# A change to a kernel

A Trainium2 kernel in Tile for eight cores. Each change is traced through the code before it is run; then its result is given, and at the end why.

## The inputs

From the reference program:

~~~python
kernel_name = 'mk_seq_preln_d1_jaxref_r4_785af5'
~~~

The reference program's inputs, by name, type and shape, before any split over the cores:

~~~text
L0_attn_x: bfloat16 [32, 512, 256]
L0_attn_Wq: bfloat16 [256, 256]
L0_attn_Wk: bfloat16 [256, 256]
L0_attn_Wv: bfloat16 [256, 256]
L0_attn_Wu: bfloat16 [256, 256]
L0_attn_bu: bfloat16 [256]
L0_ffn_W_r: bfloat16 [256, 256]
L0_ffn_W_k: bfloat16 [256, 256]
L0_ffn_W_v: bfloat16 [256, 256]
L0_ffn_mu_r: bfloat16 [256]
L0_ffn_mu_k: bfloat16 [256]
~~~

## The kernel

This version passes the check below.

~~~python
import numpy as np
from concourse import bass, mybir
BF = mybir.dt.bfloat16
F32 = mybir.dt.float32
ACT = mybir.ActivationFunctionType
ALU = mybir.AluOpType
NB = 4
T = 512
C = 256
NCORES = 8
ND = 2
RC_MAX = 1e25
RC_MIN = 1e-30
def input_shard_spec():
    return {"L0_attn_x": (("core_a", "core_b", "hbm"), None, None)}
def _np_bf16(a):
    return a.astype(mybir.dt.np(BF))
def kernel(tc, ins, outs):
    nc = tc.nc
    x_d = ins["L0_attn_x"]
    out_d = outs[0]
    half = 128
    theta = (1.0 / 10000.0 ** (np.arange(half, dtype=np.float32) / np.float32(half))).astype(np.float32)
    ang = theta[:, None] * np.arange(T, dtype=np.float32)[None, :]
    cs_np = np.stack([np.cos(ang), np.sin(ang)], axis=1).astype(np.float32)
    cs_d = nc.inline_tensor(_np_bf16(cs_np.reshape(128, 2 * T)), name="rope_cs")
    id_d = nc.inline_tensor(_np_bf16(np.eye(128, dtype=np.float32)), name="ident")
    aug_d = nc.inline_tensor(_np_bf16(np.stack([np.zeros((4, 4 * T)), np.ones((4, 4 * T))]).astype(np.float32)), name="aug")
    ET = mybir.EngineType
    from contextlib import ExitStack
    with ExitStack() as es:
        const = es.enter_context(tc.tile_pool(name="const", bufs=1))
        wk = es.enter_context(tc.tile_pool(name="wk", bufs=2))
        wk4 = es.enter_context(tc.tile_pool(name="wk4", bufs=5))
        wkp = es.enter_context(tc.tile_pool(name="wkp", bufs=10))
        ps_s = es.enter_context(tc.tile_pool(name="ps_s", bufs=3, space=bass.MemoryType.PSUM))
        ps_av = es.enter_context(tc.tile_pool(name="ps_av", bufs=1, space=bass.MemoryType.PSUM))
        ps_m = es.enter_context(tc.tile_pool(name="ps_m", bufs=1, space=bass.MemoryType.PSUM))
        every = const.tile([128, 2 * NB - 2, NCORES, 2 * C], BF, name="every")
        evl = [const.tile([128, NCORES, C + (2 if i == 2 else 0)], BF, name=f"evl{i}") for i in range(4)]
        main = es.enter_context(ExitStack())
        cc_ = main.enter_context(tc.collective(replica_groups=[list(range(8))],
                                               shared_outs=[every[:]] + [e[:] for e in evl], sems=2 * NB + 2))
        engines = {ET.PE, ET.Activation, ET.DVE, ET.Pool, ET.SP}
        main.enter_context(tc.manual_schedule(engines=engines))
        def mt(shape, dt, name):
            return ps_m.tile(shape, dt, tag="m", name=name)
        def st_(shape, dt, name):
            return ps_s.tile(shape, dt, tag="s", name=name)
        xt = [const.tile([128, 4, C], BF, name=f"x{b}") for b in range(NB)]
        ident = const.tile([128, 128], BF, name="identb")
        cs = const.tile([128, 2, T], BF, name="cs")
        def load_x(b, t0, t1, eng):
            eng.dma_start(out=xt[b][:, t0:t1, :],
                              in_=x_d[b, 128 * t0:128 * t1].rearrange("(a p) c -> p a c", p=128))
        def load_w(name, perm, eng):
            w = const.tile([128, 2, C], BF, name="w_" + name)
            src = ins[name]
            pat = "(p a) c -> p a c" if perm else "(a p) c -> p a c"
            eng.dma_start(out=w[:], in_=src[:, :].rearrange(pat, a=2))
            return w
        load_x(0, 0, 2, nc.sync)
        w_q = load_w("L0_attn_Wq", True, nc.scalar)
        load_x(0, 2, 4, nc.sync)
        nc.scalar.dma_start(out=ident[:], in_=id_d[:, :])
        nc.sync.dma_start(out=cs[:].rearrange("p a t -> p (a t)"), in_=cs_d[:, :])
        w_k = load_w("L0_attn_Wk", True, nc.scalar)
        w_v = load_w("L0_attn_Wv", False, nc.scalar)
        load_x(1, 0, 4, nc.sync)
        late = {}
        for key, name in (("r", "L0_ffn_W_r"), ("u", "L0_attn_Wu"), ("k", "L0_ffn_W_k"), ("v", "L0_ffn_W_v")):
            late[key] = load_w(name, False, nc.sync)
        mhalf = const.tile([128, 4], F32, name="mhalf")
        nc.gpsimd.memset(mhalf[:], -0.5)
        mu = const.tile([128, 2, 2], F32, name="mu")
        bu = const.tile([128, C], F32, name="bu")
        bub = const.tile([128, C], BF, name="bub")
        avg = const.tile([128, 128], BF, name="avg")
        qk = [const.tile([128, 4, 2, T], BF, name=f"qk{i}") for i in range(2)]
        va = [const.tile([128, 4, 16, 17], BF, name=f"va{i}") for i in range(2)]
        nc.vector.memset(qk[0][:].rearrange("p a b t -> p (a b t)").bitcast(F32), 0.0)
        nc.gpsimd.memset(va[0][:, :, :, 16:17], 1.0)
        def late_loads():
            for b in range(2, NB):
                load_x(b, 0, 4, nc.sync)
            nc.gpsimd.dma_start(out=mu[:, 0, :], in_=ins["L0_ffn_mu_r"][:].rearrange("(a p) -> p a", p=128))
            nc.gpsimd.dma_start(out=mu[:, 1, :], in_=ins["L0_ffn_mu_k"][:].rearrange("(a p) -> p a", p=128))
            nc.gpsimd.dma_start(out=bu[:], in_=ins["L0_attn_bu"][:].unsqueeze(0).broadcast_to([128, C]))
            nc.gpsimd.memset(qk[1][:].rearrange("p a b t -> p (a b t)").bitcast(F32), 0.0)
            nc.gpsimd.memset(va[1][:, :, :, 16:17], 1.0)
            nc.gpsimd.memset(avg[:], 1.0 / 128)
            nc.gpsimd.tensor_copy(bub[:], bu[:])
        def transpose_w(w, p):
            for cc in range(2):
                for dd in range(2):
                    nc.tensor.transpose(p[:, cc, dd * 128:(dd + 1) * 128], w[:, dd, cc * 128:(cc + 1) * 128], ident[:])
        def wt_tile(name):
            return const.tile([128, 2, C], BF, name="wt_" + name)
        ffw = {}
        def ffn_u():
            p = mt([128, 2, C], BF, "pw")
            transpose_w(late["u"], p)
            ffw["u"] = wt_tile("u")
            nc.vector.tensor_copy(ffw["u"][:], p[:])
        def ffn_plain(key):
            p = mt([128, 2, C], BF, "pw")
            transpose_w(late[key], p)
            ffw[key] = wt_tile("f" + key)
            nc.vector.tensor_copy(ffw[key][:], p[:])
        def fold_mu(key, i):
            a, bb = (w_q, w_k) if i == 0 else (w_v, late["u"])
            nc.gpsimd.tensor_tensor(out=a[:], in0=ffw[key][:], in1=mu[:, i, :].unsqueeze(2).broadcast_to([128, 2, C]), op=ALU.mult)
            nc.gpsimd.tensor_tensor(out=bb[:], in0=ffw[key][:], in1=a[:], op=ALU.subtract)
            ffw[key + "a"], ffw[key + "b"] = a, bb
        def ffn_v():
            p = mt([128, 2, C], BF, "pw")
            transpose_w(late["v"], p)
            ffw["v"] = wt_tile("v2")
            nc.vector.tensor_scalar_mul(ffw["v"][:], p[:], 0.5)
        def ln_stats(src, n):
            st = wk4.tile([128, n, 6], F32, tag=f"st{n}", name="st")
            mv = wk4.tile([128, n, 2], F32, tag=f"mv{n}", name="mv")
            rs = wk4.tile([128, n], F32, tag=f"rs{n}", name="rs")
            for i in range(n):
                nc.vector.bn_stats(out=st[:, i, :], in_=src[:, i, :])
            for i in range(n):
                nc.vector.bn_aggr(out=mv[:, i, :], in_=st[:, i, :])
            nc.vector.tensor_scalar(out=rs[:], in0=mv[:, :, 1], scalar1=1e-5, scalar2=None, op0=ALU.add)
            nc.gpsimd.tensor_tensor(out=rs[:], in0=rs[:], in1=mhalf[:, :n], op=ALU.pow)
            return mv, rs
        def ln_apply(src, n, out, mv, rs):
            for i in range(n):
                nc.vector.tensor_scalar(out=out[:, i, :], in0=src[:, i, :], scalar1=mv[:, i, 0:1],
                                        scalar2=rs[:, i:i + 1], op0=ALU.subtract, op1=ALU.mult)
        rcs = const.tile([128, 4 * NB, 2, 8, 1], F32, name="rcs")
        state = {}
        xnT = [None] * NB
        xb = [None] * NB
        def pre_stats(b, h):
            state[("mv", h)] = ln_stats(xt[b][:, 2 * h:2 * h + 2, :], 2)
        def pre_apply(b):
            xn = wk.tile([128, 4, C], BF, tag="xn", name="xn")
            state["xn"] = xn
            for h in range(2):
                ln_apply(xt[b][:, 2 * h:2 * h + 2, :], 2, xn[:, 2 * h:2 * h + 2, :], *state[("mv", h)])
        def pre_xb(b, t0):
            if t0 == 0:
                xb[b] = wk.tile([128, 4, C], F32, tag="xb", name="xb")
            for t in range(t0, t0 + 2):
                nc.gpsimd.tensor_tensor(out=xb[b][:, t, :], in0=xt[b][:, t, :], in1=bu[:], op=ALU.add)
        def pre_xnT(b):
            xn = state["xn"]
            p = mt([128, 2, T], BF, "pxt")
            for cc in range(2):
                for t in range(4):
                    nc.tensor.transpose(p[:, cc, t * 128:(t + 1) * 128], xn[:, t, cc * 128:(cc + 1) * 128], ident[:])
            xnT[b] = wk.tile([128, 2, T], BF, tag="xnT", name="xnT")
            nc.vector.tensor_copy(xnT[b][:], p[:])
        def proj(b, w_i, e, p, t0, t1):
            wt = (wt_q, wt_k)[w_i]
            wtv = wt[:].rearrange("p a (e d) -> p a e d", e=2)
            for cc in range(2):
                nc.tensor.matmul(p, lhsT=wtv[:, cc, e, :], rhs=xnT[b][:, cc, t0:t1], start=(cc == 0), stop=(cc == 1))
        def pre_proj(b, w_i, e):
            if e == 0:
                state[("tt", w_i)] = wk.tile([128, 4, T], BF, tag="ropet", name="ropet")
            p = mt([128, T], F32, "pqk")
            proj(b, w_i, e, p[:], 0, T)
            eo = wk.tile([128, T], BF, tag="eo", name="eo")
            nc.vector.tensor_copy(eo[:], p[:])
            state[("eo", w_i, e)] = eo
        def pre_cs(w_i, e, eng):
            eng.tensor_tensor(out=state[("tt", w_i)][:, 2 * e:2 * e + 2, :],
                              in0=state[("eo", w_i, e)][:].unsqueeze(1).broadcast_to([128, 2, T]), in1=cs[:], op=ALU.mult)
        def rope(b, w0, w1, eng_re, eng_im, tt, t0, t1, tag, q2=None):
            n = t1 - t0
            pool = wk if tag == "f" else const
            re = pool.tile([128, w1 - w0, n], BF, tag="re" + tag, name="re")
            im = pool.tile([128, w1 - w0, n], BF, tag="im" + tag, name="im")
            eng_re.tensor_tensor(out=re[:], in0=tt[:, :, 0, :], in1=tt[:, :, 3, :], op=ALU.subtract)
            eng_im.tensor_tensor(out=im[:], in0=tt[:, :, 1, :], in1=tt[:, :, 2, :], op=ALU.add)
            for g in range(4):
                for r, (t_, q_) in enumerate(((re, nc.sync), (im, q2 or nc.sync))):
                    q_.dma_start(out=qk[b % 2][r:128:4, g, w0:w1, t0:t1], in_=t_[32 * g:32 * g + 32, :, :])
        def pre_v(b, tp, p=None, eng=None):
            if p is None:
                p = mt([128, 2, C], F32, "pv")
            for t in range(2):
                tok = (2 * tp + t) * 128
                for cc in range(2):
                    nc.tensor.matmul(p[:, t, :], lhsT=xnT[b][:, cc, tok:tok + 128], rhs=wt_v[:, cc, :],
                                     start=(cc == 0), stop=(cc == 1))
            if eng is None:
                nc.vector.tensor_copy(va[b % 2][:, 2 * tp:2 * tp + 2, :, 0:16],
                                      p[:].rearrange("p t (h d) -> p t h d", d=16))
            else:
                nc.scalar.copy(va[b % 2][:, 2 * tp:2 * tp + 2, :, 0:16],
                               p[:].rearrange("p t (h d) -> p t h d", d=16))
        x2T = [None] * NB
        def post_at(u):
            at = state[("attn", u)]
            p = mt([128, 2, 256], BF, "pat")
            for cc in range(2):
                for t in range(2):
                    nc.tensor.transpose(p[:, cc, t * 128:(t + 1) * 128], at[:, t, cc * 128:(cc + 1) * 128], ident[:])
            atT = wk.tile([128, 2, 256], BF, tag="atT", name="atT")
            nc.vector.tensor_copy(atT[:], p[:])
            state[("atT", u)] = atT
        def post_wu(u):
            b, qh = divmod(u, 2)
            atT = state[("atT", u)]
            p2 = mt([128, 2, C], F32, "pwu")
            for t in range(2):
                for cc in range(2):
                    nc.tensor.matmul(p2[:, t, :], lhsT=atT[:, cc, t * 128:(t + 1) * 128], rhs=ffw["u"][:, cc, :],
                                     start=(cc == 0), stop=(cc == 1))
            x1 = wk.tile([128, 2, C], F32, tag="x1", name="x1")
            nc.vector.tensor_tensor(out=x1[:], in0=p2[:], in1=xb[b][:, 2 * qh:2 * qh + 2, :], op=ALU.add)
            state[("x1", u)] = x1
        def post_stats(u):
            state["mv2"] = ln_stats(state[("x1", u)], 2)
        def post_apply(u):
            x2n = wk.tile([128, 2, C], BF, tag="x2n", name="x2n")
            ln_apply(state[("x1", u)], 2, x2n, *state["mv2"])
            state["x2n"] = x2n
        def post_x2T(u):
            b, qh = divmod(u, 2)
            x2n = state["x2n"]
            p = mt([128, 2, 256], BF, "px2")
            for cc in range(2):
                for t in range(2):
                    nc.tensor.transpose(p[:, cc, t * 128:(t + 1) * 128], x2n[:, t, cc * 128:(cc + 1) * 128], ident[:])
            if qh == 0:
                x2T[b] = wk.tile([128, 2, 2 + T], BF, tag="x2T", name="x2T")
                nc.vector.memset(x2T[b][:, :, 0:2], 0.0)
            o = 2 + 256 * qh
            xx = x2T[b]
            nc.vector.tensor_copy(xx[:, :, o:o + 256], p[:])
            dx = wk.tile([128, 2, 256], BF, tag="dx", name="dx")
            xp = xx[:, :, o - 1:o + 255]
            nc.vector.tensor_tensor(out=dx[:], in0=xx[:, :, o:o + 256], in1=xp, op=ALU.subtract)
            xk = wk.tile([128, 2, 256], BF, tag="xk", name="xk")
            xr = wk.tile([128, 2, 256], BF, tag="xr", name="xr")
            state[("xk", u)], state[("xr", u)] = xk, xr
            state["dx"] = dx
        def post_mix(u, eng_r):
            b, qh = divmod(u, 2)
            o = 2 + 256 * qh
            xp, dx, xk, xr = x2T[b][:, :, o - 1:o + 255], state["dx"], state[("xk", u)], state[("xr", u)]
            for cc in range(2):
                nc.vector.scalar_tensor_tensor(out=xk[:, cc, :], in0=dx[:, cc, :], scalar=mu[:, 1, cc:cc + 1],
                                               in1=xp[:, cc, :], op0=ALU.mult, op1=ALU.add)
            if eng_r is None:
                return
            if eng_r is nc.vector:
                for cc in range(2):
                    nc.vector.scalar_tensor_tensor(out=xr[:, cc, :], in0=dx[:, cc, :], scalar=mu[:, 0, cc:cc + 1],
                                                   in1=xp[:, cc, :], op0=ALU.mult, op1=ALU.add)
                return
            nc.gpsimd.tensor_tensor(out=xr[:], in0=dx[:], in1=mu[:, 0, :].unsqueeze(2).broadcast_to([128, 2, 256]),
                                    op=ALU.mult)
            nc.gpsimd.tensor_tensor(out=xr[:], in0=xr[:], in1=xp, op=ALU.add)
        def post_k(u):
            xk = state[("xk", u)]
            p = mt([128, 2, 256], F32, "pk")
            for f in range(2):
                for cc in range(2):
                    nc.tensor.matmul(p[:, f, :], lhsT=ffw["k"][:, cc, f * 128:(f + 1) * 128],
                                     rhs=xk[:, cc, :], start=(cc == 0), stop=(cc == 1))
            ks = wk.tile([128, 2, 256], BF, tag="ks", name="ks")
            rk = wk.tile([128, 2, 256], BF, tag="rk", name="rk")
            nc.vector.tensor_scalar_max(rk[:], p[:], 0.0)
            nc.vector.tensor_tensor(out=ks[:], in0=rk[:], in1=rk[:], op=ALU.mult)
            state[("ks", u)] = ks
        def post_r(u):
            xr = state[("xr", u)]
            p2 = mt([128, 2, C], F32, "pr")
            for t in range(2):
                for cc in range(2):
                    nc.tensor.matmul(p2[:, t, :], lhsT=xr[:, cc, 128 * t:128 * t + 128], rhs=ffw["r"][:, cc, :],
                                     start=(cc == 0), stop=(cc == 1))
            state["zr"] = p2
        def post_tanh(u):
            th = wk.tile([128, 2, C], F32, tag="th", name="th")
            nc.scalar.activation(th[:], state["zr"][:], ACT.Tanh, scale=0.5)
            state[("th", u)] = th
        def post_v2(u, y_eng=nc.gpsimd):
            b, qh = divmod(u, 2)
            ks, th, x1 = state[("ks", u)], state[("th", u)], state[("x1", u)]
            p = mt([128, 2, C], F32, "pv2")
            for t in range(2):
                for f in range(2):
                    nc.tensor.matmul(p[:, t, :], lhsT=ks[:, f, t * 128:(t + 1) * 128], rhs=ffw["v"][:, f, :],
                                     start=(f == 0), stop=(f == 1))
            o = wk.tile([128, 2, C], F32, tag="o", name="o")
            nc.vector.scalar_tensor_tensor(out=o[:], in0=th[:], scalar=1.0, in1=p[:], op0=ALU.add, op1=ALU.mult)
            y = wk.tile([128, 2 * C], BF, tag="y", name="y")
            (y_eng or nc.vector).tensor_tensor(out=y[:], in0=o[:].rearrange("p a c -> p (a c)"),
                                    in1=x1[:].rearrange("p a c -> p (a c)"), op=ALU.add)
            if y_eng is None:
                return y
            cc_.remote_dma_broadcast_einops(every[:, u], y[:], remote_sem=cc_.sems[u], repeat="R p f -> S p R f")
        def store(u):
            b, qh = divmod(u, 2)
            cc_.wait_inc(cc_.sems[u], 16, acquire=[every[:, u]])
            store_rows(u)
        def store_rows(u):
            b, qh = divmod(u, 2)
            for t in range(2):
                o0 = qh * 256 + t * 128
                nc.sync.dma_start(
                    out=out_d[:, o0:o0 + 128, :].rearrange("(r b) p c -> b p r c", b=NB)[b],
                    in_=every[:, u, :, t * C:(t + 1) * C])
        NSLOT = 8 * 2 * NB
        order = [(g, kp) for g in range(4) for kp in range(2)]
        order0 = [(g, kp) for kp in range(2) for g in range(4)]
        def gk(k):
            return order0[k] if k < 8 and not state.get("redo") else order[k % 8]
        s_tiles = {}
        p_tiles = {}
        LAST = NSLOT - 16
        def split(k):
            return k >= LAST and not state.get("redo")
        def emit_S(k):
            u, i = divmod(k, 8)
            b, qh = divmod(u, 2)
            g, kp = gk(k)
            if split(k):
                sub, g = divmod(k - LAST, 4)
                q0 = sub * 128
                tl = [st_([128, 2, 4, 128], F32, "s") for _ in range(2)]
                for kc in range(4):
                    for j in range(4):
                        nc.tensor.matmul(tl[j // 2][:, j % 2, kc, :],
                                         lhsT=qk[b % 2][32 * j:32 * j + 32, g, 1, kc * 128:(kc + 1) * 128],
                                         rhs=qk[b % 2][32 * j:32 * j + 32, g, 0, q0:q0 + 128],
                                         start=(kc == 0), stop=(kc == 3), skip_group_check=True)
                s_tiles[k] = tl
                return
            tl = [st_([128, 2, 2, 256], F32, "s") for _ in range(2)]
            for kl in range(2):
                for j in range(4):
                    kc = 2 * kp + kl
                    nc.tensor.matmul(tl[j // 2][:, j % 2, kl, :],
                                     lhsT=qk[b % 2][32 * j:32 * j + 32, g, 1, kc * 128:(kc + 1) * 128],
                                     rhs=qk[b % 2][32 * j:32 * j + 32, g, 0, qh * 256:(qh + 1) * 256],
                                     start=(kl == 0), stop=(kl == 1), skip_group_check=True)
            s_tiles[k] = tl
        def emit_exp(k, h):
            p = wkp.tile([128, 2, 2, 256], BF, tag="p", name="p")
            if split(k):
                p = p[:].rearrange("p j a q -> p j (a q)").rearrange("p j (c q) -> p j c q", c=4)
                nc.scalar.activation(p, s_tiles[k][h][:], ACT.Exp, scale=0.25)
            else:
                nc.scalar.activation(p[:], s_tiles[k][h][:], ACT.Exp, scale=0.25)
            p_tiles[(k, h)] = p
        def emit_AV(k, hh):
            u, i = divmod(k, 8)
            b, qh = divmod(u, 2)
            g, kp = gk(k)
            if split(k):
                sub, g = divmod(k - LAST, 4)
                if g % 2 == 0 and hh == 0:
                    full = state["avf"] = ps_av.tile([128, 512], F32, tag="av", name="av")
                    state["av"] = full[:, 0:136].rearrange("p (h d) -> p h d", d=17)
                    if g == 0:
                        state[("attn7", sub)] = wk.tile([128, C], BF, tag="attn", name="attn7")
                av = state["av"]
                p = p_tiles.pop((k, hh))
                for jj in range(2):
                    j = 2 * hh + jj
                    for kc in range(4):
                        nc.tensor.matmul(av[:, 4 * (g % 2) + j, :], lhsT=p[:, jj, kc, :], rhs=va[b % 2][:, kc, 4 * g + j, :],
                                         start=(g % 2, j, kc) == (0, 0, 0), stop=(g % 2, j, kc) == (1, 3, 3),
                                         skip_group_check=True)
                if (g % 2, hh) == (1, 1):
                    rc = rcs[:, 2 * u + g // 2, sub % 2]
                    nc.vector.reciprocal(rc, av[:, :, 16:17])
                    hb = (g // 2) * 128
                    nc.vector.tensor_tensor(
                        out=state[("attn7", sub)][:, hb:hb + 128].rearrange("p (h d) -> p h d", d=16),
                        in0=av[:, :, 0:16], in1=rc.broadcast_to([128, 8, 16]), op=ALU.mult)
                return
            if (g % 2, kp, hh) == (0, 0, 0):
                full = state["avf"] = ps_av.tile([128, 512], F32, tag="av", name="av")
                state["av"] = full[:, 0:272].rearrange("p (t h d) -> p t h d", t=2, d=17)
                if g == 0:
                    state[("attn", u)] = wk.tile([128, 2, C], BF, tag="attn", name="attn")
            av = state["av"]
            p = p_tiles.pop((k, hh))
            for jj in range(2):
                j = 2 * hh + jj
                for kl in range(2):
                    for t in range(2):
                        first = (g % 2, kp, j, kl, t) == (0, 0, 0, 0, 0)
                        last = (g % 2, kp, j, kl, t) == (1, 1, 3, 1, 1)
                        nc.tensor.matmul(av[:, t, 4 * (g % 2) + j, :], lhsT=p[:, jj, kl, t * 128:(t + 1) * 128],
                                         rhs=va[b % 2][:, 2 * kp + kl, 4 * g + j, :], start=first, stop=last,
                                         skip_group_check=True)
            if (g % 2, kp, hh) == (1, 1, 1):
                rc = rcs[:, 2 * u + g // 2]
                nc.vector.reciprocal(rc, av[:, :, :, 16:17])
                hb = (g // 2) * 128
                nc.vector.tensor_tensor(
                    out=state[("attn", u)][:, :, hb:hb + 128].rearrange("p t (h d) -> p t h d", d=16),
                    in0=av[:, :, :, 0:16], in1=rc.broadcast_to([128, 2, 8, 16]), op=ALU.mult)
        def keep_clock(n):
            for _ in range(n):
                nc.tensor.matmul(state["avf"][:, 272:512], lhsT=ident[:], rhs=wt_q[:, 0, 0:240], start=False, stop=False,
                                 skip_group_check=True)
        av_plan = {k: [(k - 1, 0), (k - 1, 1)] for k in range(1, NSLOT + 1)}
        for k, src in ((3, ()), (4, ()), (5, (4,)), (6, (5,)), (7, (2, 3)), (8, (6, 7))):
            av_plan[k] = [(i, h) for i in src for h in range(2)]
        B7 = NB - 1
        def tt_(shape, dt, name):
            return wk.tile(shape, dt, tag=name, name=name)
        def l_at(t, ccs, eng):
            if ("atT7", t) not in state:
                state[("atT7", t)] = tt_([128, 2, 128], BF, "atT")
            p = mt([128, len(ccs), 128], BF, "pat")
            for i, cc in enumerate(ccs):
                nc.tensor.transpose(p[:, i, :], state[("attn7", t)][:, cc * 128:(cc + 1) * 128], ident[:])
            eng(state[("atT7", t)][:, ccs[0]:ccs[-1] + 1, :], p[:])
        def l_wu(t):
            p = mt([128, C], F32, "pwu")
            for cc in range(2):
                nc.tensor.matmul(p[:], lhsT=state[("atT7", t)][:, cc, :], rhs=ffw["u"][:, cc, :], start=(cc == 0), stop=(cc == 1))
            x1 = state[("x17", t)] = const.tile([128, 1, C], F32, name=f"x1q{t}")
            nc.vector.tensor_tensor(out=x1[:, 0, :], in0=p[:], in1=xb[B7][:, t, :], op=ALU.add)
        def l_stats(t):
            state[("ln7", t)] = ln_stats(state[("x17", t)], 1)
        def tail_wu(t, cc):
            if cc == 0:
                pw = state["pw7"] = st_([128, C], F32, "pwu")
                nc.tensor.matmul(pw[:], lhsT=ident[:], rhs=xt[B7][:, t, :], start=True, stop=False)
                nc.tensor.matmul(pw[:], lhsT=avg[:], rhs=bub[:], start=False, stop=False)
            nc.tensor.matmul(state["pw7"][:], lhsT=state[("atT7", t)][:, cc, :], rhs=ffw["u"][:, cc, :], start=False, stop=(cc == 1))
        def tail_stats(t):
            x1 = state[("x17", t)] = const.tile([128, 1, C], F32, name=f"x1q{t}")
            state[("ln7", t)] = ln_stats(state["pw7"][:].unsqueeze(1), 1)
            nc.scalar.copy(x1[:, 0, :], state["pw7"][:])
        def l_apply(t):
            x2n = state[("x2n7", t)] = tt_([128, 1, C], BF, "x2n")
            ln_apply(state[("x17", t)], 1, x2n, *state[("ln7", t)])
        def l_x2T(t, eng, alloc=mt):
            p = alloc([128, 2, 128], BF, "px2")
            for cc in range(2):
                nc.tensor.transpose(p[:, cc, :], state[("x2n7", t)][:, 0, cc * 128:(cc + 1) * 128], ident[:])
            ot = 2 + 128 * t
            if t == 0:
                x2T[B7] = wk.tile([128, 2, 2 + T], BF, tag="x2T", name="x2T")
                nc.vector.memset(x2T[B7][:, :, 0:2], 0.0)
            eng(x2T[B7][:, :, ot:ot + 128], p[:])
        def l_mix(t):
            ot = 2 + 128 * t
            xx = x2T[B7]
            dx = tt_([128, 2, 128], BF, "dx")
            xp = xx[:, :, ot - 1:ot + 127]
            nc.vector.tensor_tensor(out=dx[:], in0=xx[:, :, ot:ot + 128], in1=xp, op=ALU.subtract)
            xk = state[("xk7", t)] = tt_([128, 2, 128], BF, "xk")
            for cc in range(2):
                nc.vector.scalar_tensor_tensor(out=xk[:, cc, :], in0=dx[:, cc, :], scalar=mu[:, 1, cc:cc + 1],
                                               in1=xp[:, cc, :], op0=ALU.mult, op1=ALU.add)
            xr = state[("xr7", t)] = tt_([128, 2, 128], BF, "xr")
            nc.gpsimd.tensor_tensor(out=xr[:], in0=dx[:], in1=mu[:, 0, :].unsqueeze(2).broadcast_to([128, 2, 128]), op=ALU.mult)
            nc.gpsimd.tensor_tensor(out=xr[:], in0=xr[:], in1=xp, op=ALU.add)
        def l_km(t, alloc):
            p = alloc([128, C], F32, "pk7")
            for f in range(2):
                for cc in range(2):
                    nc.tensor.matmul(p[:, f * 128:(f + 1) * 128], lhsT=ffw["k"][:, cc, f * 128:(f + 1) * 128],
                                     rhs=state[("xk7", t)][:, cc, :], start=(cc == 0), stop=(cc == 1))
            rk = state[("rk7", t)] = tt_([128, 2, 128], BF, "rk")
            nc.vector.tensor_scalar_max(rk[:].rearrange("p a c -> p (a c)"), p[:], 0.0)
            l_sq(t)
        def l_rm(t, alloc):
            p = state[("zr7", t)] = alloc([128, C], F32, "pr7")
            for cc in range(2):
                nc.tensor.matmul(p[:], lhsT=state[("xr7", t)][:, cc, :], rhs=ffw["r"][:, cc, :], start=(cc == 0), stop=(cc == 1))
        def l_k(t, alloc=mt, tail=False):
            ot = 2 + 128 * t
            p = alloc([128, C], F32, "pk7")
            for f in range(2):
                for i, (w, sh) in enumerate((("ka", 0), ("kb", 1))):
                    for cc in range(2):
                        nc.tensor.matmul(p[:, f * 128:(f + 1) * 128], lhsT=ffw[w][:, cc, f * 128:(f + 1) * 128],
                                         rhs=x2T[B7][:, cc, ot - sh:ot - sh + 128], start=(i + cc == 0), stop=(i + cc == 2))
            rk = state[("rk7", t)] = tt_([128, 2, 128], BF, "rk")
            if tail:
                nc.scalar.activation(rk[:].rearrange("p a c -> p (a c)"), p[:], ACT.Relu)
            else:
                nc.vector.tensor_scalar_max(rk[:].rearrange("p a c -> p (a c)"), p[:], 0.0)
                l_sq(t)
        def l_sq(t):
            ks = state[("ks7", t)] = tt_([128, 2, 128], BF, "ks")
            nc.vector.tensor_tensor(out=ks[:], in0=state[("rk7", t)][:], in1=state[("rk7", t)][:], op=ALU.mult)
        def l_r(t, alloc=mt):
            ot = 2 + 128 * t
            p = state[("zr7", t)] = alloc([128, C], F32, "pr7")
            for i, (w, sh) in enumerate((("ra", 0), ("rb", 1))):
                for cc in range(2):
                    nc.tensor.matmul(p[:], lhsT=x2T[B7][:, cc, ot - sh:ot - sh + 128], rhs=ffw[w][:, cc, :],
                                     start=(i + cc == 0), stop=(i + cc == 2))
        def l_tanh(t):
            th = state[("th7", t)] = tt_([128, C], F32, "th")
            nc.scalar.activation(th[:], state[("zr7", t)][:], ACT.Tanh, scale=0.5)
        yl = [None] * 4
        def l_v2(t, y_eng, alloc=mt):
            l_pv(t, alloc)
            l_y(t, y_eng)
        def l_pv(t, alloc):
            pv2 = alloc([128, C], F32, "pv2")
            for f in range(2):
                nc.tensor.matmul(pv2[:], lhsT=state[("ks7", t)][:, f, :], rhs=ffw["v"][:, f, :], start=(f == 0), stop=(f == 1))
            state[("pv7", t)] = pv2
        def l_y(t, y_eng):
            pv2 = state[("pv7", t)]
            oo = tt_([128, C], F32, "o")
            nc.vector.scalar_tensor_tensor(out=oo[:], in0=state[("th7", t)][:], scalar=1.0, in1=pv2[:], op0=ALU.add, op1=ALU.mult)
            if yl[t] is None:
                yl[t] = tt_([128, C], BF, "y")
            state[("y7", t)] = y_eng.tensor_tensor(out=yl[t][:, 0:C], in0=oo[:], in1=state[("x17", t)][:, 0, :], op=ALU.add)
            cc_.remote_dma_broadcast_einops(evl[t][:], yl[t][:], remote_sem=cc_.sems[2 * NB - 2 + t], repeat="R p f -> S p R f")
        def l_store(t):
            cc_.wait_inc(cc_.sems[2 * NB - 2 + t], 16, acquire=[evl[t][:]])
            return store_last(t)
        def store_last(t):
            return nc.sync.dma_start(out=out_d[:, t * 128:(t + 1) * 128, :].rearrange("(r b) p c -> b p r c", b=NB)[B7],
                                     in_=evl[t][:, :, 0:C])
        lim = const.tile([128, 4], F32, name="lim")
        def range_limits(i0, i1, c):
            rcf = rcs[:, i0:i1].rearrange("p u t h o -> p (u t h o)")
            nc.vector.tensor_reduce(out=lim[:, c:c + 1], in_=rcf, axis=mybir.AxisListType.X, op=ALU.max)
            nc.vector.tensor_reduce(out=lim[:, c + 1:c + 2], in_=rcf, axis=mybir.AxisListType.X, op=ALU.min)
        def range_flag():
            over = tt_([128, 1], F32, "over")
            flag = tt_([128, 1], BF, "flag")
            hi = tt_([128, 1], F32, "lhi")
            lo = tt_([128, 1], F32, "llo")
            nc.vector.tensor_tensor(out=hi[:], in0=lim[:, 0:1], in1=lim[:, 2:3], op=ALU.max)
            nc.vector.tensor_tensor(out=lo[:], in0=lim[:, 1:2], in1=lim[:, 3:4], op=ALU.min)
            nc.vector.tensor_scalar(out=over[:], in0=hi[:], scalar1=RC_MAX, scalar2=None, op0=ALU.is_gt)
            nc.vector.scalar_tensor_tensor(out=flag[:], in0=lo[:], scalar=RC_MIN, in1=over[:], op0=ALU.is_lt, op1=ALU.max)
            state["flag"] = flag
        def flag_mean(eng):
            pf = ps_av.tile([128, 2], F32, tag="av", name="pflag")
            nc.tensor.matmul(pf[:, 0:1], lhsT=avg[:], rhs=state["flag"][:], start=True, stop=True)
            eng(yl[2][:, C:C + 2], pf[:, 0:1].broadcast_to([128, 2]))
        jobs = {}
        def at(k, pos, fn):
            jobs.setdefault((k, pos), []).append(fn)
        def run(k, pos):
            for f in jobs.get((k, pos), []):
                f()
        for u in range(2 * NB - 2):
            k0 = 8 * (u + 1)
            if u < 2 * NB - 3:
                v2 = (13, "b", post_v2) if u < 2 * NB - 4 else (11, "a", post_v2)
                steps = ((1, "a", post_at), (2, "a", post_wu), (2, "b", post_stats), (4, "a", post_apply), (5, "a", post_x2T),
                         (5, "b", lambda u: post_mix(u, nc.gpsimd)), (7, "a", post_k), (8, "a", post_r), (8, "t", post_tanh),
                         v2, (15, "b", store))
            else:
                steps = ((1, "a", post_at), (2, "a", post_wu), (2, "b", post_stats), (3, "b", post_apply), (5, "a", post_x2T),
                         (5, "b", lambda u: post_mix(u, nc.gpsimd)), (7, "a", post_k), (8, "a", post_r), (8, "t", post_tanh),
                         (10, "a", post_v2), (13, "b", store))
            for s_, pos, fn in steps:
                at(min(k0 + s_, NSLOT + 1), pos, lambda u=u, fn=fn: fn(u))
        at(45, "b", lambda: fold_mu("r", 0))
        at(50, "b", lambda: fold_mu("k", 1))
        cp = nc.vector.tensor_copy
        pool = nc.gpsimd
        for t, plan in enumerate((
                ((53, "a", "at"), (54, "a", "wu"), (54, "b", "ap"), (55, "b", "xT"), (55, "b", "mx"), (57, "a", "k"), (58, "a", "r"),
                 (58, "t", "th"), (60, "a", "v2"), (62, "b", "st")),
                ((57, "a", "at"), (57, "b", "wu"), (58, "b", "ap"), (59, "b", "xT"), (59, "b", "mx"), (61, "a", "k"), (62, "a", "r"),
                 (62, "t", "th"), (63, "b", "v2")),
                ((61, "a", "at"), (61, "b", "wu"), (62, "b", "ap"), (63, "a", "xT")))):
            for k, pos, what in plan:
                at(k, pos, {"at": lambda t=t: l_at(t, (0, 1), cp), "wu": lambda t=t: (l_wu(t), l_stats(t)),
                            "ap": lambda t=t: l_apply(t), "xT": lambda t=t: l_x2T(t, cp), "k": lambda t=t: l_km(t, mt), "mx": lambda t=t: l_mix(t),
                            "r": lambda t=t: l_rm(t, mt), "th": lambda t=t: l_tanh(t), "v2": lambda t=t: l_v2(t, pool),
                            "st": lambda t=t: l_store(t)}[what])
        at(57, "b", lambda: range_limits(0, 4 * NB - 4, 0))
        at(63, "b", lambda: l_at(3, (0,), nc.scalar.copy))
        at(1, "b", late_loads)
        at(2, "a", ffn_v)
        at(3, "a", lambda: ffn_plain("r"))
        at(7, "a", ffn_u)
        at(8, "a", lambda: ffn_plain("k"))
        at(7, "b", lambda: pre_xb(0, 0))
        at(8, "b", lambda: pre_xb(0, 2))
        for b in range(1, NB):
            k0 = 16 * (b - 1)
            d = 1 if b == 1 else 0
            at(k0 + 2 if b == 1 else k0 - 2, "b", lambda b=b: pre_stats(b, 0))
            at(k0 + 2 if b == 1 else k0, "b", lambda b=b: pre_stats(b, 1))
            at(k0 + 3 if b == 1 else k0 + 1, "b", lambda b=b: pre_apply(b))
            at(k0 + 3 + d, "a", lambda b=b: pre_xnT(b))
            for s_, pos, w_i, e, eng in ((4 + d, "a", 1, 0, nc.gpsimd), (6, "a", 1, 1, nc.gpsimd),
                                         (9, "b", 0, 0, nc.gpsimd), (11, "a", 0, 1, nc.vector)):
                at(k0 + s_, pos, lambda b=b, w_i=w_i, e=e: pre_proj(b, w_i, e))
                at(k0 + s_, "b", lambda w_i=w_i, e=e, eng=eng: pre_cs(w_i, e, eng))
            at(k0 + 7, "b", lambda b=b: rope(b, 1, 2, nc.gpsimd, nc.gpsimd, state[("tt", 1)][:].unsqueeze(1), 0, T, "f"))
            at(k0 + 11, "b", lambda b=b: rope(b, 0, 1, nc.gpsimd, nc.gpsimd, state[("tt", 0)][:].unsqueeze(1), 0, T, "f"))
            at(k0 + 12, "a", lambda b=b: pre_v(b, 0))
            at(k0 + 14, "a", lambda b=b: pre_v(b, 1))
            at(k0 + 15, "b", lambda b=b: pre_xb(b, 0))
            at(k0 + 17, "b", lambda b=b: pre_xb(b, 2))
        pq = st_([128, 2, C], BF, "pwq")
        transpose_w(w_q, pq)
        wt_q = wt_tile("q")
        nc.scalar.copy(wt_q[:], pq[:])
        pk_ = st_([128, 2, C], BF, "pwk")
        transpose_w(w_k, pk_)
        wt_k = wt_tile("k")
        nc.scalar.copy(wt_k[:], pk_[:])
        wt_v = wt_tile("v")
        xnT[0] = wk.tile([128, 2, T], BF, tag="xnT", name="xnT")
        xn0 = wk.tile([128, 4, C], BF, tag="xn", name="xn")
        mvs = [ln_stats(xt[0][:, 2 * h:2 * h + 2, :], 2) for h in range(2)]
        def half_xnT(h):
            ln_apply(xt[0][:, 2 * h:2 * h + 2, :], 2, xn0[:, 2 * h:2 * h + 2, :], *mvs[h])
            p = mt([128, 2, 256], BF, "pxt")
            for cc in range(2):
                for t in range(2):
                    nc.tensor.transpose(p[:, cc, t * 128:(t + 1) * 128], xn0[:, 2 * h + t, cc * 128:(cc + 1) * 128], ident[:])
            nc.vector.tensor_copy(xnT[0][:, :, 256 * h:256 * h + 256], p[:])
        def half_proj(h, w_i, alloc, tt, via_act=True):
            for e in range(2):
                pp = alloc[e]([128, 256], F32, "pqk")
                proj(0, w_i, e, pp[:], 256 * h, 256 * h + 256)
                src = pp
                if via_act:
                    src = wk.tile([128, 256], BF, tag="eoh", name="eoh")
                    nc.scalar.copy(src[:], pp[:])
                nc.vector.tensor_tensor(out=tt[:, 2 * e:2 * e + 2, :], in0=src[:].unsqueeze(1).broadcast_to([128, 2, 256]),
                                        in1=cs[:, :, 256 * h:256 * h + 256], op=ALU.mult)
        def second_half(w_i, alloc, via_act, q2=None):
            tt = wk.tile([128, 1, 4, 256], BF, tag="ropet", name="tth1")
            half_proj(1, w_i, alloc, tt[:, 0], via_act)
            rope(0, w_i, w_i + 1, nc.vector, nc.vector, tt, 256, 512, "h1", q2=q2)
        half_xnT(0)
        tt0 = wk.tile([128, 2, 4, 256], BF, tag="ropet", name="tth0")
        half_proj(0, 0, (st_, st_), tt0[:, 0])
        half_proj(0, 1, (st_, st_), tt0[:, 1])
        rope(0, 0, 2, nc.vector, nc.vector, tt0, 0, 256, "h0", q2=nc.gpsimd)
        half_xnT(1)
        pv = st_([128, 2, C], BF, "pwv")
        transpose_w(w_v, pv)
        nc.scalar.copy(wt_v[:], pv[:])
        second_half(1, (st_, mt), True, q2=nc.gpsimd)
        emit_S(0)
        emit_exp(0, 0)
        emit_exp(0, 1)
        pre_v(0, 0)
        at(0, "b", lambda: pre_v(0, 1))
        at(1, "a", lambda: second_half(0, (mt, mt), False))
        for k in range(NSLOT + 2):
            if k + 1 < NSLOT:
                emit_S(k + 1)
                emit_exp(k + 1, 0)
            run(k, "a")
            for w in av_plan.get(k, ()):
                emit_AV(*w)
                if w[1] == 0 and k >= 44:
                    keep_clock(ND)
            run(k, "b")
            run(k, "t")
            if k + 1 < NSLOT:
                emit_exp(k + 1, 1)
        yl[2] = tt_([128, C + 2], BF, "y")
        def av_(shape, dt, name):
            return ps_av.tile(shape, dt, tag="av", name=name)
        tail_wu(3, 0)
        l_k(2, st_, True)
        l_at(3, (1,), cp)
        l_sq(2)
        tail_wu(3, 1)
        tail_stats(3)
        range_limits(4 * NB - 4, 4 * NB, 2)
        l_r(2, st_)
        l_tanh(2)
        range_flag()
        flag_mean(nc.scalar.copy)
        l_pv(2, st_)
        l_apply(3)
        l_x2T(3, cp)
        l_y(2, pool)
        l_k(3, st_, True)
        l_r(3, st_)
        l_tanh(3)
        l_sq(3)
        l_v2(3, nc.vector)
        l_store(1)
        st2 = l_store(2)
        tc.add_manual_dep(st2.ins, state[("y7", 3)].ins.name,
                          mybir.DependencyInfo(mybir.DependencyClass.Sync, mybir.DependencyReason.DATA),
                          reason="the last broadcast takes the DMA engines first")
        l_store(3)
        unsafe = tt_([1, 1], F32, "unsafe")
        unsafe_i = tt_([1, 1], mybir.dt.int32, "unsafe_i")
        nc.vector.tensor_reduce(out=unsafe[:], in_=evl[2][0:1, :, C], axis=mybir.AxisListType.X, op=ALU.max)
        nc.vector.tensor_scalar(out=unsafe_i[:], in0=unsafe[:], scalar1=128.0, scalar2=None, op0=ALU.mult)
        main.close()
        redo_rv = nc.values_load(unsafe_i[0:1, 0:1], engines=[ET.PE, ET.Activation, ET.DVE, ET.Pool, ET.SP],
                                 min_val=0, max_val=NCORES * 128)
        with tc.If(redo_rv > 0):
            with ExitStack() as slow:
                cc2 = slow.enter_context(tc.collective(replica_groups=[list(range(8))],
                                                       shared_outs=[every[:]] + [e[:] for e in evl], sems=1))
                slow.enter_context(tc.manual_schedule(engines=engines))
                state["redo"] = True
                for b in range(NB):
                    q = qk[b % 2]
                    pre_stats(b, 0)
                    pre_stats(b, 1)
                    pre_apply(b)
                    pre_xnT(b)
                    for w_i in (1, 0):
                        for e in range(2):
                            pre_proj(b, w_i, e)
                            pre_cs(w_i, e, nc.vector)
                        rope(b, w_i, w_i + 1, nc.vector, nc.vector, state[("tt", w_i)][:].unsqueeze(1), 0, T, "f")
                    pre_v(b, 0)
                    pre_v(b, 1)
                    pre_xb(b, 0)
                    pre_xb(b, 2)
                    aug = [aug_d[i].rearrange("p (g t) -> p g t", g=4) for i in range(2)]
                    nc.sync.dma_start(out=q[2:128:32, :, 1, :], in_=aug[0])
                    mx = wk.tile([128, 4, 4, 4], F32, tag="mx", name="mx")
                    for t in range(4):
                        for g in range(4):
                            for j in range(4):
                                p = mt([128, T], F32, "pmx")
                                nc.tensor.matmul(p[:], lhsT=q[32 * j:32 * j + 32, g, 0, t * 128:(t + 1) * 128],
                                                 rhs=q[32 * j:32 * j + 32, g, 1, :], start=True, stop=True)
                                nc.vector.tensor_reduce(out=mx[:, t, g, j:j + 1], in_=p[:], axis=mybir.AxisListType.X,
                                                        op=ALU.max)
                    nm = wk.tile([128, 64], BF, tag="nm", name="nm")
                    nc.vector.tensor_scalar_mul(nm[:], mx[:].rearrange("p t g j -> p (t g j)"), -1.0)
                    pn = mt([64, 128], BF, "pnm")
                    nc.tensor.transpose(pn[:], nm[:], ident[:])
                    nmT = wk.tile([64, 128], BF, tag="nmT", name="nmT")
                    nc.vector.tensor_copy(nmT[:], pn[:])
                    for t in range(4):
                        for g in range(4):
                            nc.sync.dma_start(out=q[2:128:32, g, 0, t * 128:(t + 1) * 128],
                                              in_=nmT[16 * t + 4 * g:16 * t + 4 * g + 4, :])
                    nc.sync.dma_start(out=q[2:128:32, :, 1, :], in_=aug[1])
                    for u in (2 * b, 2 * b + 1):
                        for k in range(8 * u, 8 * u + 8):
                            emit_S(k)
                            for h in range(2):
                                emit_exp(k, h)
                            for h in range(2):
                                emit_AV(k, h)
                        post_at(u)
                        post_wu(u)
                        post_stats(u)
                        post_apply(u)
                        post_x2T(u)
                        post_mix(u, nc.vector)
                        post_k(u)
                        post_r(u)
                        post_tanh(u)
                        yy = post_v2(u, None)
                        if u < 2 * NB - 2:
                            cc2.remote_dma_broadcast_einops(every[:, u], yy[:], remote_sem=cc2.sems[0], repeat="R p f -> S p R f")
                        else:
                            for t in range(2):
                                e = evl[2 * (u % 2) + t]
                                w = e.shape[2]
                                yt = wk.tile([128, w], BF, tag="y", name="yl")
                                if w > C:
                                    nc.vector.memset(yt[:], 0.0)
                                nc.vector.tensor_copy(yt[:, 0:C], yy[:, t * C:(t + 1) * C])
                                cc2.remote_dma_broadcast_einops(e[:], yt[:], remote_sem=cc2.sems[0], repeat="R p f -> S p R f")
                cc2.wait_inc(cc2.sems[0], 16 * (2 * NB + 2), acquire=[every[:]] + [e[:] for e in evl])
                for u in range(2 * NB - 2):
                    store_rows(u)
                for t in range(4):
                    store_last(t)
~~~

## The check

Each version is built for the chip and then run in the instruction-level simulator with its race detector on. The run must end, and the outputs must be finite and agree with the reference within bounds. A version can fail by a data race, a semaphore race, a deadlock, NaN or inf, wrong values, a read of memory that it has not written, or a refusal by the build. The simulator fills memory that was never written with NaN and refuses most reads of bytes that still belong to an earlier tile. Tile gives a tile its slot at its first write; tiles of one tag take their slots in the order in which the code first writes them, while other ready work may be reordered; a deadlock over slots is found when the kernel is built.

## Change 1, to the kernel above

~~~diff
--- before.py
+++ after.py
@@ -570,15 +570,15 @@
         cp = nc.vector.tensor_copy
         pool = nc.gpsimd
         for t, plan in enumerate((
-                ((53, "a", "at"), (54, "a", "wu"), (54, "b", "ap"), (55, "b", "xT"), (55, "b", "mx"), (57, "a", "k"), (58, "a", "r"),
-                 (58, "t", "th"), (60, "a", "v2"), (62, "b", "st")),
-                ((57, "a", "at"), (57, "b", "wu"), (58, "b", "ap"), (59, "b", "xT"), (59, "b", "mx"), (61, "a", "k"), (62, "a", "r"),
-                 (62, "t", "th"), (63, "b", "v2")),
-                ((61, "a", "at"), (61, "b", "wu"), (62, "b", "ap"), (63, "a", "xT")))):
+                ((53, "b", "at"), (54, "b", "wu"), (55, "b", "ap"), (57, "b", "xT"), (57, "b", "mx"), (59, "a", "k"), (60, "a", "r"),
+                 (60, "t", "th"), (62, "a", "v2"), (65, "b", "st")),
+                ((57, "a", "at"), (58, "b", "wu"), (59, "b", "ap"), (61, "b", "xT"), (61, "b", "mx"), (63, "a", "k"), (63, "b", "r"),
+                 (63, "t", "th")),
+                ((61, "a", "at"), (62, "b", "wu")))):
             for k, pos, what in plan:
                 at(k, pos, {"at": lambda t=t: l_at(t, (0, 1), cp), "wu": lambda t=t: (l_wu(t), l_stats(t)),
-                            "ap": lambda t=t: l_apply(t), "xT": lambda t=t: l_x2T(t, cp), "k": lambda t=t: l_km(t, mt), "mx": lambda t=t: l_mix(t),
-                            "r": lambda t=t: l_rm(t, mt), "th": lambda t=t: l_tanh(t), "v2": lambda t=t: l_v2(t, pool),
+                            "ap": lambda t=t: l_apply(t), "xT": lambda t=t: l_x2T(t, cp), "k": lambda t=t: l_km(t, mt if t == 0 else st_), "mx": lambda t=t: l_mix(t),
+                            "r": lambda t=t: l_rm(t, mt if t == 0 else st_), "th": lambda t=t: l_tanh(t), "v2": lambda t=t: l_v2(t, pool),
                             "st": lambda t=t: l_store(t)}[what])
         at(57, "b", lambda: range_limits(0, 4 * NB - 4, 0))
         at(63, "b", lambda: l_at(3, (0,), nc.scalar.copy))
@@ -662,7 +662,7 @@
             run(k, "a")
             for w in av_plan.get(k, ()):
                 emit_AV(*w)
-                if w[1] == 0 and k >= 44:
+                if w[1] == 0 and 44 <= k < 64:
                     keep_clock(ND)
             run(k, "b")
             run(k, "t")
@@ -672,22 +672,25 @@
         def av_(shape, dt, name):
             return ps_av.tile(shape, dt, tag="av", name=name)
         tail_wu(3, 0)
-        l_k(2, st_, True)
         l_at(3, (1,), cp)
-        l_sq(2)
+        l_apply(2)
         tail_wu(3, 1)
         tail_stats(3)
+        l_x2T(2, nc.scalar.copy, st_)
+        l_v2(1, pool, av_)
         range_limits(4 * NB - 4, 4 * NB, 2)
-        l_r(2, st_)
+        l_k(2, st_, True)
+        l_sq(2)
+        range_flag()
+        l_r(2)
         l_tanh(2)
-        range_flag()
+        l_apply(3)
+        l_pv(2, st_)
+        l_x2T(3, cp, av_)
         flag_mean(nc.scalar.copy)
-        l_pv(2, st_)
-        l_apply(3)
-        l_x2T(3, cp)
         l_y(2, pool)
         l_k(3, st_, True)
-        l_r(3, st_)
+        l_r(3)
         l_tanh(3)
         l_sq(3)
         l_v2(3, nc.vector)
~~~

### Trace

1. Hunk order.
 - Plan table: moves t=0, 1 and 2 jobs to later slots k. It drops t=1's "v2" and t=2's "ap" and "xT". `l_km` and `l_rm` for t=1 use `st_` (tag "s", 3 slots) instead of `mt` (tag "m", 1 slot).
 - Loop: `keep_clock` now runs only for `44 <= k < 64`; it touches `avf` columns 272:512.
 - Tail: reordered. It gains `l_apply(2)`, `l_x2T(2, nc.scalar.copy, st_)` and `l_v2(1, pool, av_)`. `l_x2T(3)` moves to `av_` (tag "av", 1 slot), and `l_r(2)` and `l_r(3)` move to `mt`. `flag_mean` follows `l_x2T(3)`.

2. Job keys. Could a job never run? `at(65, "b")` is t=0's store, and `for k in range(NSLOT + 2)` runs k = 0..65, so it runs. All other keys are at most 63. Per tile: t=0 at, wu, ap, xT, mx, k, r, th, v2, st in the table; t=1 all but v2 in the table, v2 in the tail, `l_store(1)` in the tail; t=2 at and wu in the table, the rest in the tail. Nothing is lost or doubled.

3. Producers of `attn7`. LAST = 48, and sub t covers k = 48+4t to 51+4t; AV(k) runs in iteration k+1.
 - attn7[0] is complete at iteration 52; `l_at(0)` is at 53 b.
 - attn7[1] is complete at 56; read at 57 a.
 - attn7[2] is complete at 60; read at 61 a.
 - attn7[3] columns 0:128 come from AV(61) at 62, and `l_at(3,(0,))` is at 63 b. Columns 128:256 come from AV(63) at 64, and `l_at(3,(1,))` is in the tail.
 - Two slots: attn7[2] is first written at 58 (AV(57)) and needs attn7[0] read (53 b). attn7[3] is first written at 62 and needs attn7[1] read (57 a). Closed.

4. Tag "m", one slot. With manual scheduling each engine keeps the written order, so it is enough that a release is written before the next first write. From 53:
 - 53 a `post_x2T(5)`, 53 b `l_at(0)`, 54 b `l_wu(0)`, 55 a `post_k(5)`
 - 56 a `post_r(5)`, with tanh at 56 t and no m user at 56 b
 - 57 a `l_at(1)`, 57 b `l_x2T(0)`, 58 a `post_v2(5)`, 58 b `l_wu(1)`, 59 a `l_km(0)`
 - 60 a `l_rm(0)`, with tanh at 60 t and nothing at 60 b
 - 61 a `l_at(2)`, 61 b `l_x2T(1)`, 62 a `l_v2(0)`, 62 b `l_wu(2)`, 63 b `l_at(3,(0,))`
 - Tail: `l_at(3,(1,))`; `l_r(2)`, then `l_tanh(2)`; `l_r(3)`, then `l_tanh(3)`; `l_v2(3)` by its default `alloc=mt`.

 The question was whether `l_r(3)` on `mt` collides with `zr7[2]`: `l_tanh(2)` is written well before it. And `l_v2(3)` follows `l_tanh(3)`. No cycle.

5. Tag "s", three slots of two banks. `emit_S(63)` at iteration 62 takes two; `emit_exp(63,1)` ends iteration 62. At 63 `k + 1 < NSLOT` is false, so no further S.
 - `l_km(1)` takes the third slot, whose exp (62,1) ended iteration 61.
 - `l_rm(1)` at 63 b and `pw7` in the tail take the two S(63) slots, both already read by exp.
 - px2 of `l_x2T(2)` follows `l_km(1)`'s read.
 - pk7 of `l_k(2)` follows `l_tanh(1)` at 63 t.
 - pv2 of `l_pv(2)` takes `pw7`'s slot, whose last reader is `nc.scalar.copy(x1...)` in `tail_stats(3)`, written earlier.
 - `l_k(3)` follows px2's copy.

 `pw7` stays open from `tail_wu(3, 0)` to `tail_wu(3, 1)`. Could a start flag clear its bits? The Trainium skill limits the clearing to the written bank and its quadrants, and between them only `l_at(3,(1,))` writes PSUM, in the m bank. Closed.

6. Tag "av", one slot. The last `avf` is taken at AV(62,0), iteration 63. Its last readers are the reciprocal and multiply of AV(63,1) at 64. Then pv2 of `l_v2(1)`, read by `l_y(1)`; px2 of `l_x2T(3)`, read by `cp`; pflag, read by `nc.scalar.copy`. Each reader is written before the next first write. `av_` is defined at the top of the tail, before use. Dropping `keep_clock` at k = 64 removes writes only to columns 272:512, which no one reads; AV reads `full[:, 0:136]`. The group's start and stop are unaffected.

7. Operands. `l_x2T(3, cp, av_)` transposes bf16 into a bf16 [128,2,128] view, 512 bytes in one bank, even contiguous runs, which the Trainium skill says land at their own addresses. `nc.scalar.copy` reads PSUM and writes SBUF; `l_y(1, pool)` adds `oo` and `x17`, both SBUF, so GpSimd never touches PSUM. `l_y`'s multiply takes one PSUM tensor, `pv2`. Legal.

8. Data for t=1 and t=2. `xk7[1]` and `xr7[1]` are written at 61 b after `l_x2T(1)` in the same position; read at 63 a and 63 b. `l_mix(1)` reads columns 129..257, with 129 from tile 0 at 57 b. `l_apply(2)` uses `x17[2]` and `ln7[2]` from 62 b. `l_k(2)` reads columns 257..385: 257 from 61 b, 258..385 from the scalar copy written before it. `l_k(3)` and `l_r(3)` read 385..513, after `l_x2T(3)`. `ka`, `kb`, `ra`, `rb` exist from 45 b and 50 b. Closed.

9. Two-slot SBUF tags.
 - atT: tile 2 (61 a) needs tile 0 read (54 b); tile 3 (63 b) needs tile 1 read (58 b).
 - x2n: pairs alternate apply and transpose in order; `l_apply(3)` needs x2n[1] read at 61 b.
 - ks: ks[2] needs ks[0] read (62 a); ks[3] needs ks[1] read in `l_v2(1)`, earlier.
 - th: th[2] needs th[0] read (62 a); th[3] needs th[1] read by `l_y(1)`.
 - rk, dx, xk, xr and o are consumed in order.

10. Tag "y". `yl[2] = tt_(...)` now comes before `l_v2(1)` makes `yl[1]`. Does that steal a slot? Slots go at first write: `l_y(1)` writes `yl[1]` first, then `flag_mean` writes `yl[2]`, then `l_y(3)`. The sequence y(5), yl[0], yl[1], yl[2], yl[3] is unchanged, and each slot's previous broadcast is written earlier. No cycle.

11. Semaphores. Broadcasts 0..3 keep sems 6..9, with one wait of 16 each. The wait for t=0 at 65 b follows its broadcast at 62 a on every core; `l_v2(1)`'s broadcast after it is not needed by that wait. `st2`'s dependency on `y7[3]` points to an instruction written earlier. Closed.

12. Range flag. `range_limits(12, 16, 2)` reads entries 12..15, all written through AV(63) at 64; `range_flag` follows, then `flag_mean`, then `l_y(2)` with its broadcast. `yl[2][:, C:C+2]` is filled before sending. Closed.

13. Weighing. No producer is missing, and every single-slot release is written before the next claim. The riskiest new access is the reuse of the one "av" slot by pv2, px2 and pflag in turn; it closes because `l_y(1)`, `cp` and the `flag_mean` copy each come before the next claim. The forecast is that the version passes.

Verdict before the run: it passes the check (chance of passing: 91 in 100).

### Result

The version passed the check.

## Why change 1 passed

A near version read memory that it had not written, or went out of bounds:

~~~text
concourse.bass_interp.WorkerFailure: Worker process crashed during simulation: 1 (exit code 1), 2 (exit code 1), 3 (exit code 1), 4 (exit code 1), 5 (exit code 1), 6 (exit code 1), 7 (exit code 1), 8 (exit code 1)
Worker 1 raised RuntimeError: Attempt to read data for sbuf tensor y_3368 (id: 381) accessed memory that's potentially conflicting with
- y_2673 (line 297, id: 312)
(The other workers' errors are in this exception's `raised`, and on stderr.)
~~~

From that version to this one:

~~~diff
--- before.py
+++ after.py
@@ -688,6 +688,6 @@
         l_pv(2, st_)
         l_x2T(3, cp, av_)
+        flag_mean(nc.scalar.copy)
         l_y(2, pool)
-        flag_mean(nc.scalar.copy)
         l_k(3, st_, True)
         l_r(3)
~~~

The easiest place to break is the pad of `yl[2]`. It is `[128, C + 2]`: `l_y(2, pool)` writes only `yl[t][:, 0:C]`, but its broadcast reads all of `yl[t][:]` into `evl[2]`. The two extra columns come only from `flag_mean`, through `eng(yl[2][:, C:C + 2], ...)`. The code's rule is that every byte sent must be written, under that tile, before the send. Change 1 moves `flag_mean(nc.scalar.copy)` behind `l_x2T(3, cp, av_)` but keeps it ahead of `l_y(2, pool)`, as the kernel before the change did.

The near version has those two lines swapped. Its broadcast reads columns C and C+1 before anything under `yl[2]` has written them, so the bytes still belong to an earlier tile of tag "y". The message says this: a read of `y_3368` meets bytes of `y_2673`. Likely `y_3368` is `yl[2]` and `y_2673` is the `[128, 2 * C]` tile of `post_v2(4)`. With two slots taken in turn, `yl[2]` follows `yl[0]` and that tile, and `yl[0]` covers only columns 0 to C-1.

The swap would also send the tile before `flag_mean` has put the mean of the range flag into it, so `unsafe` would be taken from stale bytes; the run stops at the refused read, so that effect is not shown.

The other reuses close too: "av" is read by `l_y(1)`, by `cp` and by the flag copy before each next claim.

On a chip. No chip run of this version is shown, and a pass in the simulator leaves that open.

The trace in hindsight. The forecast was right. Step 12 decided it: `flag_mean`, "then `l_y(2)` with its broadcast", with the two columns "filled before sending". Step 10 supports it by the order of first writes in tag "y". 

Step 13 named the "av" slot as the riskiest access, while the near version failed on the order that step 12 had closed in one line. Steps 4 to 6 rest on each engine keeping written order under `manual_schedule`, whose body is not printed. The pass settles, for the simulator, the slot chains of "m", "s" and "av" and the absence of a cycle.

To carry over. When a tail is reordered around a send of a whole tile, list which instruction writes each column range of that tile, the flag or pad columns included, and check that all of them precede the send.
